# A change to a kernel

A Trainium2 kernel in raw Bass. Each change is traced through the code before it is run; then its result is given, and at the end why.

## The inputs

From the reference program:

~~~python
kernel_name = 'mk_flamingo_gated_d1_seqx_r4_f62d6f'
~~~

The reference program's inputs, by name, type and shape:

~~~text
x: float32 [16, 100, 512]
ctx_2048: float32 [16, 361, 512]
mask_BxS2_bf1: bool [16, 361]
g_xattn: float32 [1]
g_ffn: float32 [1]
L0_xattn_Wq: float32 [512, 512]
L0_xattn_Wk: float32 [512, 128]
L0_xattn_Wv: float32 [512, 128]
L0_xattn_Wo: float32 [512, 512]
L0_ffn_w_gate: float32 [2048, 512]
L0_ffn_w_up: float32 [2048, 512]
L0_ffn_w_down: float32 [512, 2048]
L0_ffn_ln_weight: float32 [2048]
~~~

## The kernel

This version passes the check below. Parts that the changes do not touch are left out, as marked.

~~~python
from contextlib import ExitStack
import concourse.bass as bass
from concourse import mybir
F32 = mybir.dt.float32
F32R = mybir.dt.float32r
BF16 = mybir.dt.bfloat16
U8 = mybir.dt.uint8
U16 = mybir.dt.uint16
ALU = mybir.AluOpType
ACT = mybir.ActivationFunctionType
AX_X = mybir.AxisListType.X
P = 128
B, SQ, D = 16, 100, 512
# ... lines 14 to 16 left out
G, HPG, DH = 4, 4, 32
H = G * HPG
HQ = HPG * SQ
# ... lines 20 to 24 left out
T = B * SQ
NT, TAIL = T // P, T % P
KT = 121
KT_AT = [0, 120, 240]
KT_USED = [120, 120, 121]
UNITS = len(KT_AT) * G
PAIRS = H // 2
ROWS_S = 3 * DH + 5
ROWS = ROWS_S + 2
XG = 4
WCH = 3 * C
QCH = 1024
QN = WCH * F // QCH
MASKED = float(2 ** 100)
ROUND = float(1.5 * 2 ** 23)
MIDDLE = 2 ** 14
LN_EPS, Q_EPS, RMS_EPS = 1e-5, 1e-5, 1e-6
ABS_EARLY = 5
ABS_AT = {2: 5, 4: 6, 6: 7, 8: 8, 10: 9, 12: 10, 14: 11}
SCORES_AT = {8 + i: (i // 4, 2 * (i % 4)) for i in range(8)}
# ... lines 45 to 63 stand in the diff
    def at(offset, name, shape, dt):
        return nc.alloc_sbuf_tensor_at(name, shape, dt, offset=offset)
    def size(shape, dt):
        n = 2 if dt == BF16 else 4
        for s in shape[1:]:
            n *= s
        return (n + 31) // 32 * 32
    def new(name, shape, dt):
        t = at(place[0], name, shape, dt)
        place[0] += size(shape, dt)
        return t
    def over(start, *specs):
        got = []
        for name, shape, dt in specs:
            got.append(at(start, name, shape, dt))
            start += size(shape, dt)
        return got, start
    ident = new("ident", [P, P], F32)
    small = new("small", [P, 224], F32)
# ... lines 83 to 87 left out
    o_t = new("o_t", [P, HPG, T], F32)
# ... lines 89 to 101 left out
    (qs_late, ks_late), r_wo = over(r_c, ("qs_late", [ROWS, G, HQ], F32R), ("ks_late", [ROWS, G, SKP], F32R))
    qs = [qs_late if i == LATE_SLOT else new(f"qs{i}", [ROWS, G, HQ], F32R) for i in range(SLOTS)]
    ks = [ks_late if i == LATE_SLOT else new(f"ks{i}", [ROWS, G, SKP], F32R) for i in range(SLOTS)]
    r_p = place[0]
    p_t = new("p_t", [KT, UNITS, HQ], F32)
# ... lines 107 to 109 left out
    (wq_f, wq_h, wq_l, xh1, abs_a0, abs_a1), e = over(
        r_w, ("wq_f", [P, C, D], F32), ("wq_h", [P, C, D], F32R), ("wq_l", [P, C, D], F32R),
        ("xh1", [P, C, HQ], F32R), ("abs_a0", [P, F], F32), ("abs_a1", [P, F], F32))
# ... lines 113 to 115 left out
    qhl, e = over(r_o, *((f"qhl{i}", [P, XG, 2, HQ], F32R) for i in range(2)))
    assert e <= r_v
    abs_b = [over(r_o + i * size([P, XG, 2, HQ], F32R), (f"abs_b{i}", [P, F], F32))[0][0] for i in range(2)]
    abs_bufs = [abs_a0, abs_a1, *abs_b]
    (xl0, xl1, xt0), e = over(r_v, ("xl0", [P, C, HQ], F32R), ("xl1", [P, C, HQ], F32R), ("xt0", [SQ, XG, D], F32))
    assert e <= r_c
    (xh0, xt1), r_x = over(r_p, ("xh0", [P, C, HQ], F32R), ("xt1", [SQ, XG, D], F32))
# ... lines 123 to 125 left out
    nm_q = new("nm_q", [SQ, 2 * H], F32R)
    nm_t = new("nm_t", [2 * H, SQ], F32R)
    row_max = [new(f"row_max{i}", [SQ, H], F32) for i in range(2)]
    inv_sum = new("inv_sum", [P, HQ], F32)
    sum_kept = new("sum_kept", [P, HQ], F32)
    log_sum = new("log_sum", [P, HQ], F32)
    assert place[0] <= nc.sbuf_usable_end
    end_all = place[0]
    (aq_f,), e = over(r_x, ("aq_f", [ROWS, G, HQ], F32))
# ... lines 135 to 138 left out
    (wo_f, wo_h, wo_l), e = over(
        r_wo, ("wo_f", [P, HPG, D], F32), ("wo_h", [P, HPG, D], F32R), ("wo_l", [P, HPG, D], F32R))
    assert e <= r_i
    (oh, ol), e = over(r_wo, ("oh", [P, HPG, P], F32R), ("ol", [P, HPG, P], F32R))
# ... lines 143 to 179 left out
    q_scratch = nc.dram_tensor("q_scratch", [B, 2, P, HQ], F32, kind="Internal").ap()
# ... lines 181 to 184 left out
    with ctx:
# ... lines 186 to 189 left out
        bank = [psum(f"bank{i}", [P, 512]) for i in range(4)]
        wide = [psum(f"wide{i}", [P, 2, 512]) for i in range(2)]
        bank4 = [wide[0][:, 0, :], wide[0][:, 1, :], wide[1][:, 0, :], wide[1][:, 1, :]]
# ... lines 193 to 195 left out
        wo_in = sem("wo_in")
# ... lines 197 to 225 left out
        s_done, s_maxed = sem("s_done"), sem("s_maxed")
        nm_split, nm_turned, nm_ready, nm_in = sem("nm_split"), sem("nm_turned"), sem("nm_ready"), sem("nm_in")
# ... lines 228 to 230 left out
        o_copied = sem("o_copied")
# ... lines 232 to 239 left out
        xd_ready, scale_step, scales_ready, c_ready = sem("xd_ready"), sem("scale_step"), sem("scales_ready"), sem("c_ready")
        ident_set = sem("ident_set")
        xq_rounded, first_turned, first_ready = sem("xq_rounded"), sem("first_turned"), sem("first_ready")
        x_whole, xq_turned = sem("x_whole"), sem("xq_turned")
        gu_done, silu_done, h_done = sem("gu_done"), sem("silu_done"), sem("h_done")
        sq_done, z_done, zmax_done = sem("sq_done"), sem("z_done"), sem("zmax_done")
        rms_step, rms_sum_set, rms_var_set, rms_set = sem("rms_step"), sem("rms_sum_set"), sem("rms_var_set"), sem("rms_set")
        qs_ready, dq_ready = sem("qs_ready"), sem("dq_ready")
        x1_kept = sem("x1_kept")
        y_rounded = sem("y_rounded")
        y_whole = [sem(f"y_whole{n}") for n in range(2)]
        y_turned = [sem(f"y_turned{n}") for n in range(2)]
        down_done, out_ready = sem("down_done"), sem("out_ready")
        out_stored = [sem(f"out_stored{i}") for i in range(2)]
        def pairs_loop(eng, first, count, step):
            with eng.Fori(0, count // 2) as i:
                for j in range(2):
                    step(i * 2 + (first + j), (first + j) % 2, i + (first + j) // 2)
        def abs_buffer(n):
# ... lines 259 to 264 stand in the diff
            for t in range(3):
                step(t, t % 2, t // 2)
            pairs_loop(eng, 3, 6, step)
            for t, rows in ((9, (P, P, P)), (10, (P, P, TAIL)), (11, (P, P, 0))):
                step(t, t % 2, t // 2, *rows)
        block = ctx.enter_context(nc.Block())
        @block.sync
        def _(sp):
            def load_x(s):
                if s >= 2:
                    sp.wait_ge(xt_done, (s - 1) * C)
                sp.dma_start(xt[s % 2][:, :, :], x[s * XG:(s + 1) * XG].rearrange("b q d -> q b d")).then_inc(x_in[s % 2], 16)
            for k in range(XG):
                sp.dma_start(xt[0][:, k, :], x[k]).then_inc(x_first[k], 16)
            for dst, src in ((ident[:, :], eye), (gate_in, gates.rearrange("(a n) -> a n", a=1).broadcast_to([P, 2])),
                             (aq_f[96:101, :, :], alibi_q), (ak_f[96:103, :, :], alibi_k), (mask_u[:, :], mask)):
                sp.dma_start(dst, src).then_inc(const_in, 16)
            sp.dma_start(wq_f[:, :, :], wq).then_inc(wq_in, 16)
            load_x(1)
# ... lines 284 to 290 left out
            def store_q(s):
                sp.wait_ge(qh_ready, (s + 1) * HPG)
                sp.wait_ge(ql_ready, (s + 1) * HPG)
# ... lines 294 to 307 left out
            def store_max(b):
                sp.wait_ge(nm_ready, b + 1)
                for part in range(2):
                    sp.dma_start(qs[b % SLOTS][ROWS_S + part:ROWS_S + part + 1, :, :].bitcast(F32).rearrange("p g (h q) -> p (g h) q", h=HPG),
                                 nm_t[H * part:H * part + H, :].bitcast(F32)).then_inc(nm_in, 16)
# ... lines 313 to 325 left out
            for b in range(B):
                if b + CT_BUFS < B:
                    load_ct(b + CT_BUFS)
                if b in QK_STEPS:
                    i = QK_STEPS[b]
                    if i == 0:
                        sp.wait_ge(mask_stored, 16)
                        sp.wait_ge(alibi_set, 6)
                        for k in range(2):
                            sp.wait_ge(q_stored[k], 16 * (B // 2))
                    sp.wait_ge(kl_ready, i + 1)
                    load_qk(i)
            def attention_step(b):
                if b == 1:
                    store_max(0)
                    sp.wait_ge(kl_ready, B)
                    load_qk(LATE_SLOT)
                elif b > 2:
                    store_max(b - 1)
# ... lines 345 to 352 stand in the diff
                for r in range(0, P, rows):
                    sp.dma_start(xb[par][r:r + rows, :], x_rows[bass.ds(t * P, rows)]).then_inc(xb_in[par], 16)
            for b in range(1, B + 1):
                attention_step(b)
                if b == 14:
                    sp.wait_ge(pv_done, 36)
                    load_xb(0, 0)
                    load_xb(1, 1)
            sp.wait_ge(quant_done, QN)
            sp.dma_start(lnw[:, :], ln_w.rearrange("(a n) -> a n", a=1).broadcast_to([P, F])).then_inc(lnw_in, 16)
            def store_out(t, par, rows=P):
                sp.wait_ge(out_ready, t + 1)
                sp.dma_start(out_rows[bass.ds(t * P, rows)], ob[par][0:rows, :]).then_inc(out_stored[par], 16)
            def turn_y(t, rows=P):
                if not (isinstance(t, int) and t == 0):
                    sp.wait_ge(down_done, t)
                for n in range(2):
                    sp.wait_ge(y_whole[n], t + 1)
                    sp.dma_start_transpose(yq[:, 8 * n:8 * n + 8, 0:rows],
# ... lines 372 to 401 left out
        def _(pool):
            def passed():
                pool.sem_inc(pool_passed, 1)
            def x_rstd(s, par, turn):
                pool.wait_ge(mv_done, (s + 1) * XG)
                passed()
                nc.gpsimd.tensor_scalar(var_eps[par][0:SQ, :], mv[par][0:SQ, 1:2 * XG:2], LN_EPS, None, ALU.add).then_inc(var_set, 1)
                pool.wait_ge(var_set, s + 1)
                nc.gpsimd.tensor_tensor(rstd[par][0:SQ, :], var_eps[par][0:SQ, :],
                                        minus_half[0:SQ, :].broadcast_to([SQ, XG]), ALU.pow).then_inc(rstd_set, 1)
# ... lines 412 to 449 left out
            def o_low(t, rows=P):
                pool.wait_ge(oh_ready, t + 1)
                for r in range(0, P, rows):
                    op = nc.gpsimd.tensor_tensor(ol[:, :, r:r + rows], o_t[:, :, bass.ds(t * P, rows)], oh[:, :, r:r + rows].bitcast(F32),
# ... lines 454 to 475 left out
            def keep_x1(t, par, turn, rows=P):
                pool.wait_ge(x1_ready, t + 1)
                if not (isinstance(t, int) and t < 2):
                    pool.wait_ge(out_stored[par], turn * 16)
                passed()
                nc.gpsimd.tensor_copy(ob[par][0:rows, :], x1[par][0:rows, :]).then_inc(x1_kept, 1)
            def ffn_step(t, par, turn, rows=P, ahead=P, ahead2=P):
# ... lines 483 to 494 left out
                keep_x1(t, par, turn, rows)
# ... lines 496 to 509 left out
        def _(act):
            def copy_high(dst, src, scale=1.0):
                return nc.scalar.activation(dst, src, ACT.Identity, scale=scale)
            def x_high(s):
                for c in range(C):
                    act.wait_ge(xt_done, s * C + (c + 1))
                    if c == 0 and s > 1:
                        act.wait_ge(q_done, (s - 1) * HPG)
                    copy_high(xh[s % 2][:, c, :], bank[c][:, 0:HQ]).then_inc(xh_ready, 1)
# ... lines 519 to 530 left out
            def q_high(s, heads):
                for h in heads:
                    act.wait_ge(q_done, s * HPG + (h + 1))
                    if h == 0 and s > 1:
                        act.wait_ge(q_stored[s % 2], 16 * XG * (s // 2))
                    copy_high(qhl[s % 2][:, :, 0, h * SQ:(h + 1) * SQ], bank4[h][:, 0:HQ].rearrange("p (b q) -> p b q", b=XG),
                              scale=float(DH) ** -0.5).then_inc(qh_ready, 1)
            def split_ctx(b):
# ... lines 539 to 541 left out
                copy_high(cth[b % 2][:, :], ct[b % CT_BUFS][:, :]).then_inc(cth_ready, 1)
            act.wait_ge(wq_in, 16)
            copy_high(wq_h[:, :, :], wq_f[:, :, :]).then_inc(wq_high, 1)
            x_high(0)
            act.wait_ge(wkv_in, 32 * C)
            copy_high(wk_h[:, :, :], wk_f[:, :, :]).then_inc(wk_high, 1)
# ... lines 548 to 566 left out
            def ctx_step(b):
                if b in ABS_AT and ABS_AT[b] + 1 < WCH:
                    load_abs(ABS_AT[b] + 1)
                if b + 1 < B:
                    split_ctx(b + 1)
                act.wait_ge(v_done, b + 1)
                copy_high(v_all[:, b, :], bank[2 + b % 2][0:KT, 0:3 * P]).then_inc(v_ready, 1)
                act.wait_ge(k_done, b + 1)
                copy_high(k_all[:, b, 0, :], bank[b % 2][:, 0:SKP]).then_inc(kh_ready, 1)
                if b == 12:
                    turned_max(0)
                if b in ABS_AT:
                    sum_abs(ABS_AT[b])
                if b == 0:
                    load_abs(ABS_EARLY)
            def exps(b, *units):
                for j in units:
                    act.wait_ge(st_done, b * UNITS + (j + 1))
                    if j % G == 0 and b > 0:
                        act.wait_ge(pv_done, b * 3 - (2 - j // G))
                    nc.scalar.activation(p_t[:, j, :], bank[j % 2][0:KT, 0:HQ], ACT.Exp).then_inc(exp_done, 1)
            def turned_max(b):
# ... lines 589 to 604 stand in the diff
            def inverse_sums(b):
                act.wait_ge(log_ready, b + 1)
                nc.scalar.activation(inv_sum[:, :], log_sum[:, :], ACT.Exp, scale=-1.0).then_inc(inv_ready, 1)
            def o_high(t, rows=P):
                if isinstance(t, int) and t < 4:
                    act.wait_ge(o_ready, O_TILES[t])
                if not (isinstance(t, int) and t == 0):
                    act.wait_ge(wo_done, t)
                for r in range(0, P, rows):
                    op = copy_high(oh[:, :, r:r + rows], o_t[:, :, bass.ds(t * P, rows)])
                op.then_inc(oh_ready, 1)
            def xq_round(t, rows=P):
                act.wait_ge(scales_ready, t + 1)
                if isinstance(t, int) and t == 1:
                    act.wait_ge(first_turned, 1)
                elif not (isinstance(t, int) and t == 0):
                    act.wait_ge(x_whole, t - 1)
                nc.scalar.activation(xq_f[0:rows, :], xd[0:rows, :], ACT.Identity,
                                     bias=(round_mid if isinstance(t, int) and t == 0 else round_up)[0:rows],
                                     scale=f_s[0:rows]).then_inc(xq_rounded, 1)
            def xq_whole(t, rows=P):
                act.wait_ge(xq_rounded, t + 1)
                if not (isinstance(t, int) and t == 1):
                    act.wait_ge(xq_turned, (t - 1) * 16)
                nc.scalar.activation(x_int[0:rows, :], xq_f[0:rows, :], ACT.Identity, bias=minus_round[0:rows]).then_inc(x_whole, 1)
            def first_out():
                act.wait_ge(first_turned, 1)
                nc.scalar.activation(xq[0][:, :, :], wide[1][:, 0, :].bitcast(U16)[:, 0:C * P].rearrange("p (c n) -> p c n", c=C),
                                     ACT.Identity, bias=minus_mid).then_inc(first_ready, 1)
# ... lines 634 to 670 stand in the diff
                act.wait_ge(gu_done, t * NJ + (j + 1))
                if not (isinstance(t, int) and t == 0 and j < 2):
                    act.wait_ge(h_done, t * NJ + (j - 1))
                nc.scalar.activation(silu_g[j % 2][0:rows, :], wide[j % 2][0:rows, 0, :], ACT.Silu,
                                     scale=f_cg[par][0:rows]).then_inc(silu_done, 1)
            def square(t, n, rows):
                act.wait_ge(h_done, t * NJ + 2 * (n + 1))
                if not (isinstance(t, int) and t == 0 and n == 0):
                    act.wait_ge(sq_done, t * 2 + n)
                if n == 0 and not (isinstance(t, int) and t == 0):
                    act.wait_ge(rms_sum_set, t)
                nc.scalar.activation(sq_junk[0:rows, :], h[0:rows, F // 2 * n:F // 2 * (n + 1)], ACT.Square,
                                     accum_out=f_ssq[0:rows, n:n + 1]).then_inc(sq_done, 1)
            def y_round(t, par, n, rows=P):
                if n == 0:
                    act.wait_ge(qs_ready, t + 1)
                half = z[par][0:rows, F // 2 * n:F // 2 * (n + 1)]
                nc.scalar.activation(half, half, ACT.Identity, bias=round_up[0:rows],
                                     scale=f_qs[par][0:rows]).then_inc(y_rounded, 1)
            def y_second(t, par, rows=P):
                act.wait_ge(y_rounded, t * 2 + 2)
                if not (isinstance(t, int) and t == 0):
                    act.wait_ge(y_turned[1], t * 16)
                nc.scalar.activation(y_int[0:rows, F // 2:F], z[par][0:rows, F // 2:F], ACT.Identity,
                                     bias=minus_round[0:rows]).then_inc(y_whole[1], 1)
            nc.scalar.preload_act_table_set("silu_and_others")
            def ffn_step(t, par, turn, rows=P, ahead=P, ahead2=P):
                behind = not (isinstance(t, int) and t == 0)
                second = isinstance(t, int) and t == 1
                if behind and not second:
                    y_round(t - 1, 1 - par, 0)
                silu(t, par, 0, rows)
                if behind:
                    y_round(t - 1, 1 - par, 0 if second else 1)
                silu(t, par, 1, rows)
                if second:
                    y_round(t - 1, 1 - par, 1)
                if behind:
# ... lines 709 to 714 stand in the diff
                    o_high(t + 2, ahead2)
                silu(t, par, 2, rows)
                if ahead and behind:
                    xq_round(t + 1, ahead)
                    xq_whole(t + 1, ahead)
                silu(t, par, 3, rows)
                square(t, 0, rows)
                square(t, 1, rows)
            def square_halves(j):
                act.wait_ge(h_done, NT * NJ + (j + 1))
                if j == 0:
                    act.wait_ge(sq_done, NT * 2)
                    act.wait_ge(rms_sum_set, NT)
                c = slice(512 * j, 512 * j + 512)
                nc.scalar.activation(sq_junk[:, c], h[:, c], ACT.Square, accum_out=f_ssq[:, j:j + 1]).then_inc(half_sums, 1)
            ffn_steps(act, ffn_step)
            y_round(NT - 1, 1, 0)
            silu(NT, 0, 0)
            silu(NT, 0, 1)
# ... lines 734 to 738 left out
            nc.scalar.activation(z[0][:, 0:512], z[0][:, 0:512], ACT.Identity, bias=round_up, scale=f_qs[0]).then_inc(first_rounded, 1)
        @block.vector
        def _(dve):
# ... lines 742 to 751 left out
            def stats_x(s, par):
                if s > 0:
                    dve.wait_ge(x_in[par], 16 * ((s + 1) // 2))
                for k in range(XG):
                    if s == 0:
                        dve.wait_ge(x_first[k], 16)
                    nc.vector.bn_stats(bn6[par][0:SQ, 6 * k:6 * k + 6], xt[par][:, k, :]).then_inc(bn_done, 1)
                for k in range(XG):
                    dve.wait_ge(bn_done, XG * s + k + 1)
                    nc.vector.bn_aggr(mv[par][0:SQ, 2 * k:2 * k + 2], bn6[par][0:SQ, 6 * k:6 * k + 6]).then_inc(mv_done, 1)
            def norm_x(s, par):
                dve.wait_ge(rstd_set, s + 1)
                for k in range(XG):
                    nc.vector.tensor_scalar(xt[par][:, k, :], xt[par][:, k, :], mv[par][0:SQ, 2 * k:2 * k + 1],
                                            rstd[par][0:SQ, k:k + 1], ALU.subtract, ALU.mult).then_inc(xn_ready, 1)
            def x_low(s):
                for c in range(C):
                    dve.wait_ge(xh_ready, s * C + c + 1)
                    nc.vector.tensor_tensor(xl[s % 2][:, c, :], bank[c][:, 0:HQ], xh[s % 2][:, c, :].bitcast(F32), ALU.subtract).then_inc(xl_ready, 1)
            def q_low(s, heads):
                for h in heads:
                    dve.wait_ge(qh_ready, s * HPG + h + 1)
                    nc.vector.scalar_tensor_tensor(
                        out=qhl[s % 2][:, :, 1, h * SQ:(h + 1) * SQ], in0=bank4[h][:, 0:HQ].rearrange("p (b q) -> p b q", b=XG),
                        scalar=float(DH) ** -0.5, in1=qhl[s % 2][:, :, 0, h * SQ:(h + 1) * SQ].bitcast(F32),
# ... lines 777 to 808 left out
            def ctx_step(b):
# ... lines 810 to 812 left out
                nc.vector.tensor_tensor(k_all[:, b, 1, :], bank[b % 2][:, 0:SKP], k_all[:, b, 0, :].bitcast(F32), ALU.subtract).then_inc(kl_ready, 1)
# ... lines 814 to 816 left out
            def weight_scales():
                dve.wait_ge(w_total, 1)
                nc.vector.tensor_scalar(w_mean, wide[1][:, 1, 400:403], 1.0 / (D * F), Q_EPS, ALU.mult, ALU.max).then_inc(wstat, 1)
# ... lines 820 to 825 left out
            def largest_scores(b, u):
                dve.wait_ge(s_done, b * PAIRS + (u + 1))
                nc.vector.tensor_reduce(row_max[b % 2][:, 2 * u:2 * u + 2], wide[u % 2][0:SQ, :, 0:SK], AX_X, ALU.max).then_inc(s_maxed, 1)
            def split_max(b):
                dve.wait_ge(s_maxed, b * PAIRS + PAIRS)
                if b > 0:
                    dve.wait_ge(nm_turned, b)
                nc.vector.tensor_scalar(nm_q[:, 0:H], row_max[b % 2][:, :], -1.0, None, ALU.mult).then_inc(nm_split, 1)
                dve.wait_ge(nm_split, b * 2 + 1)
                nc.vector.scalar_tensor_tensor(out=nm_q[:, H:2 * H], in0=row_max[b % 2][:, :], scalar=-1.0,
                                               in1=nm_q[:, 0:H].bitcast(F32), op0=ALU.mult, op1=ALU.subtract).then_inc(nm_split, 1)
            def normalise(b, step):
                if step == 0:
                    dve.wait_ge(inv_ready, b + 1)
                    nc.vector.tensor_tensor(log_sum[:, :], sum_kept[:, :], inv_sum[:, :], ALU.mult).then_inc(newton_step, 1)
                elif step == 1:
                    dve.wait_ge(newton_step, b * 2 + 1)
                    nc.vector.scalar_tensor_tensor(out=log_sum[:, :], in0=log_sum[:, :], scalar=2.0, in1=inv_sum[:, :],
                                                   op0=ALU.subtract, op1=ALU.mult).then_inc(newton_step, 1)
                else:
                    dve.wait_ge(newton_step, b * 2 + 2)
                    o = o_t[:, :, bass.ds(b * SQ, SQ)]
                    nc.vector.scalar_tensor_tensor(out=o, in0=o, scalar=-1.0, in1=log_sum[:, :].rearrange("p (h q) -> p h q", h=HPG),
                                                   op0=ALU.mult, op1=ALU.mult).then_inc(o_ready, 1)
            for b in range(B):
# ... lines 851 to 853 left out
                if b in SCORES_AT:
                    old, first = SCORES_AT[b]
                    for u in range(first, first + 2):
                        largest_scores(old, u)
                if b == 11:
                    split_max(0)
            def normalise_last():
                dve.wait_ge(o_copied, B * 2)
                nc.vector.reciprocal(inv_sum[:, :], sum_kept[:, :]).then_inc(newton_step, 1)
                dve.wait_ge(newton_step, B * 2 - 1)
                o = o_t[:, :, (B - 1) * SQ:B * SQ]
                nc.vector.tensor_tensor(o, o, inv_sum[:, :].rearrange("p (h q) -> p h q", h=HPG), ALU.mult).then_inc(o_ready, 1)
            split_max(1)
            weight_sums()
            weight_scales()
            for b in range(2, B):
                for u in range(PAIRS):
                    largest_scores(b, u)
                    if b >= 3:
                        for step in NORMALISE_BEHIND.get(u, ()):
                            normalise(b - 3, step)
                split_max(b)
                if b == 10:
                    dve.wait_ge(wo_high, 1)
                    nc.vector.tensor_tensor(wo_l[:, :, :], wo_f[:, :, :], wo_h[:, :, :].bitcast(F32), ALU.subtract).then_inc(wo_low, 1)
            def residual(t, par, turn, rows=P):
                r = slice(0, rows)
                dve.wait_ge(wo_done, t + 1)
                dve.wait_ge(xb_in[par], turn * 16 + (32 if isinstance(t, int) and t == NT else 16))
                if not (isinstance(t, int) and t < 2):
                    dve.wait_ge(x1_kept, t - 1)
                product = wide[t][:, t, :] if isinstance(t, int) and t < 2 else bank[0][:, :]
                nc.vector.scalar_tensor_tensor(out=x1[par][r, :], in0=product[r, :], scalar=gate_t[r, 0:1], in1=xb[par][r, :],
                                               op0=ALU.mult, op1=ALU.add).then_inc(x1_ready, 1)
            def x1_stats(t, par, rows=P):
                dve.wait_ge(x1_ready, t + 1)
                nc.vector.bn_stats(f_bn[0:rows], x1[par][0:rows, :]).then_inc(ln_step, 1)
            def x1_mean_var(t, rows=P):
                dve.wait_ge(ln_step, t * 2 + 1)
                dve.sem_inc(dve_passed, 1)
                nc.vector.bn_aggr(f_mv[0:rows], f_bn[0:rows]).then_inc(ln_step, 1)
            def center(t, par, rows=P):
                r = slice(0, rows)
# ... lines 897 to 919 left out
            def by_up(t, j, rows=P):
# ... lines 921 to 925 left out
                nc.vector.tensor_tensor(h[r, 512 * j:512 * j + 512], silu_g[j % 2][r, :], wide[j % 2][r, 1, :], ALU.mult).then_inc(h_done, 1)
# ... lines 927 to 952 left out
            def second_sublayer(t, par, rows=P):
# ... lines 954 to 956 left out
                nc.vector.scalar_tensor_tensor(out=ob[par][r, :], in0=bank[1][r, :], scalar=f_dq[par][r], in1=ob[par][r, :],
                                               op0=ALU.mult, op1=ALU.add).then_inc(out_ready, 1)
            def ffn_step(t, par, turn, rows=P, ahead=P, ahead2=P):
# ... lines 960 to 964 left out
                if ahead and not first:
                    residual(t + 1, 1 - par, (t + 1) // 2 if isinstance(t, int) else turn + par, ahead)
# ... lines 967 to 991 left out
            nc.vector.tensor_copy(ident_b[:, :], ident[:, :]).then_inc(ident_set, 1)
# ... lines 993 to 997 left out
            for step in range(3):
                normalise(B - 3, step)
# ... lines 1000 to 1002 left out
            for step in range(3):
                normalise(B - 2, step)
# ... lines 1005 to 1016 left out
            def halves_joined():
# ... lines 1018 to 1022 left out
                nc.vector.tensor_tensor(f_ssq[:, 0:1], f_half[:, 0:1], bank[3][:, 0:1], ALU.add).then_inc(half_sums, 1)
                nc.vector.tensor_tensor(f_zm, f_half[:, 1:2], bank[3][:, 1:2], ALU.max).then_inc(rms_step, 1)
# ... lines 1025 to 1044 left out
        def _(pe):
# ... lines 1046 to 1053 left out
            def turn_x(s):
                for c in range(C):
                    for k in range(XG):
# ... lines 1057 to 1060 left out
                        mm = nc.tensor.transpose(bank[c][:, k * SQ:(k + 1) * SQ], xt[s % 2][:, k, c * P:(c + 1) * P], ident[0:SQ, 0:SQ])
                    mm.then_inc(xt_done, 1)
            def project_q(s, heads):
# ... lines 1064 to 1066 left out
                for h in heads:
                    if s > 0:
                        pe.wait_ge(ql_ready, HPG * (s - 1) + h + 1)
                    cs = slice(h * P, (h + 1) * P)
                    three_pass(bank4[h][:, 0:HQ], [((wq_h[:, c, cs], wq_l[:, c, cs]), (xh[s % 2][:, c, :], xl[s % 2][:, c, :]))
# ... lines 1072 to 1079 left out
            def ctx_step(b):
# ... lines 1081 to 1084 left out
                for kt, k0 in enumerate(KT_AT):
                    for c in range(C):
                        mm = nc.tensor.matmul(bank[2 + b % 2][0:KT, kt * P:(kt + 1) * P], tile[:, c * SK + k0:c * SK + k0 + KT],
                                              wv_f[:, c, :], start=(c == 0), stop=(c == C - 1))
                mm.then_inc(v_done, 1)
                pe.wait_ge(ctl_ready, b + 1)
                if b >= 2:
                    pe.wait_ge(kl_ready, b - 1)
                three_pass(bank[b % 2][:, 0:SKP], [((wk_h[:, c, :], wk_l[:, c, :]),
                                                    (cth[b % 2][:, c * SK:c * SK + SKP], ctl[b % 2][:, c * SK:c * SK + SKP]))
                                                   for c in range(C)]).then_inc(k_done, 1)
            def weight_totals():
                pe.wait_ge(wstat, 1)
                pe.wait_ge(s_maxed, 2 * PAIRS)
                nc.tensor.matmul(wide[1][:, 1, 400:403], ones_all[:, :], w_sum, start=True, stop=True).then_inc(w_total, 1)
            def scores(b, u):
                if u == 0:
                    pe.wait_ge(qk_in[b % SLOTS], qk_count(b))
                if b == 2 and u == 1:
# ... lines 1104 to 1111 stand in the diff
                                          ks[b % SLOTS][0:ROWS_S, g, :], start=True, stop=True)
                mm.then_inc(s_done, 1)
            def scores_t(b, j):
                kt, g = divmod(j, G)
                if j == 0:
                    pe.wait_ge(nm_in, b * 32 + 32)
                    if b == 0:
                        pe.wait_ge(v_ready, B)
                        pe.wait_ge(kl_ready, B)
                if b > 0 or j > 1:
                    pe.wait_ge(exp_done, b * UNITS + (j - 1))
                nc.tensor.matmul(bank[j % 2][0:KT, 0:HQ], ks[b % SLOTS][:, g, KT_AT[kt]:KT_AT[kt] + KT], qs[b % SLOTS][:, g, :],
                                 start=True, stop=True).then_inc(st_done, 1)
# ... lines 1125 to 1132 stand in the diff
                for g in range(G):
                    mm = nc.tensor.matmul(bank[3][32 * g:32 * g + 32, 0:HQ], ones_keys[0:n, :], p_t[0:n, kt * G + g, :],
                                          start=(kt == 0), stop=(kt == 2), tile_position=(0, 32 * g))
# ... lines 1136 to 1142 stand in the diff
                        continue
                    if kind == "t":
# ... lines 1145 to 1151 stand in the diff
            for b in range(B):
                ctx_step(b)
                if b == 12:
                    turn_maxima(0)
                if b in SCORES_AT:
                    new, first = SCORES_AT[b]
                    for u in range(first, first + 2):
                        scores(new, u)
            for u in range(PAIRS):
                if u > 0:
                    behind(1, u)
            weight_totals()
            for b in range(2, B):
                for u in range(PAIRS):
                    scores(b, u)
                    behind(b, u)
            def attention_out(t, rows=P):
                pe.wait_ge(ol_ready, t + 1)
                if isinstance(t, int) and t == 0:
                    pe.wait_ge(wo_low, 1)
                    pe.wait_ge(s_maxed, B * PAIRS)
                elif isinstance(t, int) and t == 1:
                    pe.wait_ge(s_maxed, B * PAIRS)
                else:
                    pe.wait_ge(x1_ready, t)
                dst = wide[t][:, t, :] if isinstance(t, int) and t < 2 else bank[0][:, :]
                three_pass(dst[0:rows, :], [((oh[:, h, 0:rows], ol[:, h, 0:rows]), (wo_h[:, h, :], wo_l[:, h, :]))
                                                for h in range(HPG)]).then_inc(wo_done, 1)
            def first_turn_xq():
                pe.wait_ge(xq_rounded, 1)
                pe.wait_ge(nm_ready, B)
                pe.wait_ge(ident_set, 1)
                dst = wide[1][:, 0, :].bitcast(BF16)
# ... lines 1185 to 1188 left out
            def gate_up(t, par, blocks, rows=P):
                for j in blocks:
                    if j == 0 and isinstance(t, int) and t == 0:
                        pe.wait_ge(first_ready, 1)
                    elif j == 0:
# ... lines 1194 to 1196 left out
                    for m in range(2):
                        for c in range(C):
                            mm = nc.tensor.matmul(wide[j % 2][0:rows, m, :], xq[par][:, c, 0:rows],
                                                  w_q[:, m * C + c, 512 * j:512 * j + 512], start=(c == 0), stop=(c == C - 1))
                    mm.then_inc(gu_done, 1)
            def down(t, n, rows=P):
                if n == 0 and not (isinstance(t, int) and t == 0):
                    pe.wait_ge(out_ready, t)
                pe.wait_ge(y_turned[n], t * 16 + 16)
                for k in range(8 * n, 8 * n + 8):
                    mm = nc.tensor.matmul(bank[1][0:rows, :], yq[:, k, 0:rows], w_q[:, 2 * C + k // 4, (k % 4) * D:(k % 4 + 1) * D],
                                          start=(k == 0), stop=(k == FC - 1))
                if n == 1:
                    mm.then_inc(down_done, 1)
            def ffn_step(t, par, turn, rows=P, ahead=P, ahead2=P):
                behind = not (isinstance(t, int) and t == 0)
                second = isinstance(t, int) and t == 1
                if second:
                    gate_up(t, par, (0, 1), rows)
                if ahead and behind:
                    attention_out(t + 1, ahead)
                if behind and not second:
                    gate_up(t, par, (0, 1), rows)
                gate_up(t, par, (2, 3), rows)
                if behind:
# ... lines 1222 to 1229 stand in the diff
            scores_t(B - 1, 5)
            values_and_sums(B - 1, 0)
            scores_t(B - 1, 6)
            scores_t(B - 1, 7)
            first_turn_xq()
            attention_out(1)
            scores_t(B - 1, 8)
            scores_t(B - 1, 9)
            values_and_sums(B - 1, 1)
            gate_up(0, 0, (0,))
            scores_t(B - 1, 10)
            scores_t(B - 1, 11)
            pe.wait_ge(x1_ready, 2)
            gate_up(0, 0, (1,))
            values_and_sums(B - 1, 2)
            def gate_up_halves(j):
                if j == 0:
                    pe.wait_ge(xq_turned, NT * 16)
                pe.wait_ge(h_done, NT * NJ + (j - 1))
                for m in range(2):
                    for c in range(C):
                        for i in range(2):
                            f0 = 512 * (j + 2 * i)
                            mm = nc.tensor.matmul(wide[j][64 * i:64 * i + 64, m, :], xq[0][:, c, 64 * i:64 * i + 64],
# ... lines 1254 to 1256 left out
            def swap_halves():
                pe.wait_ge(half_sums, 4)
                for i in range(2):
                    mm = nc.tensor.matmul(bank[3][64 * i:64 * i + 64, 0:2], ident[:, 64 - 64 * i:128 - 64 * i], f_half[:, 0:2],
                                          start=True, stop=True, tile_position=(0, 64 * i))
                mm.then_inc(halves_swapped, 1)
            def down_halves():
                pe.wait_ge(out_ready, NT)
                pe.wait_ge(halves_turned, 16)
                for k in range(8):
                    for i in range(2):
                        f = 8 * i + k
                        mm = nc.tensor.matmul(bank[1][0:TAIL, :], yq_halves[:, k, 64 * i:64 * i + 64],
# ... lines 1270 to 1279 left out
def _constants():
# ... lines 1281 to 1283 left out
    slopes = (np.float32(2.0 ** -0.5) ** np.arange(1, H + 1, dtype=np.float32)).astype(np.float32)
    m = np.repeat(slopes[:, None], SQ, 1)
    mq = (m * np.arange(SQ, dtype=np.float32)[None, :]).astype(np.float32)
# ... lines 1287 to 1291 left out
    return rows_q.reshape(5, G, HQ), rows_k.reshape(7, G, SKP), np.eye(P, dtype=np.float32)
def kernel(x, ctx_2048, mask_BxS2_bf1, g_xattn, g_ffn, L0_xattn_Wq, L0_xattn_Wk, L0_xattn_Wv, L0_xattn_Wo,
# ... lines 1294 to 1300 left out
    wq = by_chunk(L0_xattn_Wq).reshape(P, C, G, HPG, DH).transpose(0, 1, 3, 4, 2).reshape(P, C, D)
    wo = np.asarray(L0_xattn_Wo).reshape(G, HPG, DH, D).transpose(0, 2, 1, 3).reshape(P, HPG, D)
# ... lines 1303 to 1305 left out
    given = {
# ... lines 1307 to 1310 left out
        "wq": wq, "wk": by_chunk(L0_xattn_Wk).reshape(P, C, G, DH).transpose(0, 1, 3, 2).reshape(P, C, P), "wv": by_chunk(L0_xattn_Wv), "wo": wo,
# ... lines 1312 to 1318 left out
    out = nc.dram_tensor("out", (B, SQ, D), F32, kind="ExternalOutput").ap()
# ... lines 1320 to 1322 left out
~~~

## The check

Each version is built for the chip and then run in the instruction-level simulator with its race detector on. The run must end, and the outputs must be finite and agree with the reference within bounds. A version can fail by a data race, a semaphore race, a deadlock, NaN or inf, wrong values, a read of memory that it has not written, or a refusal by the build. The simulator fills memory that was never written with NaN and refuses most reads of bytes that still belong to an earlier tile.

## Change 1, to the kernel above

~~~diff
--- before.py
+++ after.py
@@ -45,19 +45,18 @@
 QK_STEPS = {5: 0, 9: 1, 13: 2}
 SLOTS = 4
 LATE_SLOT = 3
-STEPS = B + 2
 STORED_K = 2 * SKP * 4
 QUANT_BYTES = QCH * 2
 NORMALISE_BEHIND = {3: (0, 1), 5: (2,)}
 O_TILES = (2, 3, 4, B)
-BEHIND = {0: [("t", 2, 4), ("t", 2, 5), ("pv", 2, 0), ("turn", 1, 0), ("t", 2, 6), ("t", 2, 7)],
-          1: [("t", 2, 8)],
-          2: [("t", 2, 9), ("t", 2, 10)],
-          3: [("t", 2, 11), ("pv", 2, 1)],
-          4: [("t", 1, 0)],
-          5: [("t", 1, 1), ("t", 1, 2), ("pv", 2, 2)],
-          6: [("t", 1, 3)],
-          7: []}
+BEHIND = {0: [("t", 2, 4)],
+          1: [("t", 2, 5), ("turn", 1, 0), ("t", 2, 6)],
+          2: [("t", 2, 7)],
+          3: [("t", 2, 8), ("pv", 2, 0), ("t", 2, 9)],
+          4: [],
+          5: [("t", 2, 10), ("t", 2, 11), ("pv", 2, 1), ("t", 1, 0), ("t", 1, 1)],
+          6: [],
+          7: [("t", 1, 2), ("pv", 2, 2), ("t", 1, 3)]}
 def flamingo_block(nc, x, ctx_t, mask, gates, wq, wk, wv, wo, w_ffn, ln_w, alibi_q, alibi_k, eye, out):
     base = (nc.sbuf_base + 31) // 32 * 32
     place = [base]
@@ -259,6 +258,8 @@
             return n % 2 if n < ABS_EARLY else 2 + (n - ABS_EARLY) % 2
         def abs_count(n):
             return (n if n < ABS_EARLY else n - ABS_EARLY) // 2 + 1
+        def turned_at(b):
+            return wide[1][0:2 * H, 0, 400:400 + SQ] if b == 0 else bank[2][0:2 * H, 400:400 + SQ]
         def qk_count(b):
             return 96 * (b // SLOTS + 1)
         def ffn_steps(eng, step):
@@ -345,8 +346,8 @@
                 if 2 <= b < B - 2:
                     sp.wait_ge(st_done, (b - 1) * UNITS)
                     load_qk(b + 2)
-                if b == 8:
-                    sp.dma_start(wo_f[:, :, :], wo).then_inc(wo_in, 16)
+                if 5 <= b <= 8:
+                    sp.dma_start(wo_f[:, b - 5, :], wo[:, b - 5, :]).then_inc(wo_in, 16)
             def load_xb(t, par, rows=P):
                 if not (isinstance(t, int) and t < 2):
                     sp.wait_ge(x1_ready, t - 1)
@@ -589,16 +590,17 @@
                 act.wait_ge(nm_turned, b + 1)
                 if b > 0:
                     act.wait_ge(nm_in, b * 32)
-                copy_high(nm_t[:, :], wide[1][0:2 * H, 0, 400:400 + SQ]).then_inc(nm_ready, 1)
+                copy_high(nm_t[:, :], turned_at(b)).then_inc(nm_ready, 1)
             def keep_pv(b):
                 act.wait_ge(pv_done, b * 3 + 3)
+                nc.scalar.activation(o_t[:, :, b * SQ:(b + 1) * SQ], bank[2][:, 0:HQ].rearrange("p (h q) -> p h q", h=HPG),
+                                     ACT.Identity).then_inc(o_copied, 1)
+            def keep_sums(b):
                 if b > 0:
                     act.wait_ge(newton_step, b * 2 - 1)
                 nc.scalar.activation(sum_kept[:, :], bank[3][:, 0:HQ], ACT.Identity).then_inc(o_copied, 1)
-                nc.scalar.activation(o_t[:, :, b * SQ:(b + 1) * SQ], bank[2][:, 0:HQ].rearrange("p (h q) -> p h q", h=HPG),
-                                     ACT.Identity).then_inc(o_copied, 1)
             def log_sums(b):
-                act.wait_ge(o_copied, b * 2 + 1)
+                act.wait_ge(o_copied, b * 2 + 2)
                 if not (isinstance(b, int) and b == 0):
                     act.wait_ge(o_ready, b)
                 nc.scalar.activation(log_sum[:, :], sum_kept[:, :], ACT.Ln).then_inc(log_ready, 1)
@@ -634,37 +636,43 @@
             def attention_step(b):
                 if b >= 2:
                     exps(b - 2, 4, 5)
+                    turned_max(b - 1)
+                    exps(b - 2, 6)
                 if b >= 3:
                     log_sums(b - 3)
-                    inverse_sums(b - 3)
-                if 2 <= b <= B:
-                    turned_max(b - 1)
-                if b == B + 1:
-                    xq_round(0)
                 if b >= 2:
-                    exps(b - 2, 6, 7)
+                    exps(b - 2, 7)
                 if b == B:
                     o_high(1)
-                if b == B + 1:
-                    first_out()
+                if b >= 3:
+                    inverse_sums(b - 3)
                 if b >= 2:
                     exps(b - 2, 8, 9, 10, 11)
-                if b <= B:
-                    exps(b - 1, 0, 1, 2)
-                if 2 <= b <= B:
+                exps(b - 1, 0, 1, 2)
+                if b >= 2:
                     keep_pv(b - 2)
-                if b <= B:
-                    exps(b - 1, 3)
+                exps(b - 1, 3)
+                if b >= 2:
+                    keep_sums(b - 2)
+            def last_attention_step():
+                exps(B - 1, 4, 5)
+                log_sums(B - 2)
+                inverse_sums(B - 2)
+                xq_round(0)
+                exps(B - 1, 6, 7)
+                first_out()
+                exps(B - 1, 8, 9, 10, 11)
             for b in range(B):
                 ctx_step(b)
-            for b in range(1, STEPS):
+            for b in range(1, B + 1):
                 attention_step(b)
                 if b == 9:
-                    act.wait_ge(wo_in, 16)
+                    act.wait_ge(wo_in, 64)
                     copy_high(wo_h[:, :, :], wo_f[:, :, :]).then_inc(wo_high, 1)
                 if b == B - 2:
                     act.wait_ge(wo_low, 1)
                     o_high(0)
+            last_attention_step()
             def silu(t, par, j, rows=P):
                 if j == 0:
                     act.wait_ge(c_ready, t * 3 + 1)
@@ -709,6 +717,7 @@
                     y_second(t - 1, 1 - par)
                 else:
                     keep_pv(B - 1)
+                    keep_sums(B - 1)
                     xq_round(1)
                     xq_whole(1)
                 if ahead2:
@@ -1104,8 +1113,8 @@
                     pe.wait_ge(w_scale_set, 1)
                 if b > 0 or u > 1:
                     pe.wait_ge(s_maxed, b * PAIRS + (u - 1))
-                if b > 0 and u == 1:
-                    pe.wait_ge(nm_ready, b)
+                if b == 1 and u == 1:
+                    pe.wait_ge(nm_ready, 1)
                 for k in range(2):
                     g, h = divmod(2 * u + k, HPG)
                     mm = nc.tensor.matmul(wide[u % 2][0:SQ, k, 0:SKP], qs[b % SLOTS][0:ROWS_S, g, h * SQ:(h + 1) * SQ],
@@ -1125,8 +1134,10 @@
             def values_and_sums(b, kt):
                 n = KT_USED[kt]
                 pe.wait_ge(exp_done, b * UNITS + G * (kt + 1))
-                if kt == 0 and b > 0:
-                    pe.wait_ge(o_copied, b * 2)
+                if kt == 0:
+                    pe.wait_ge(nm_ready, min(b + 2, B))
+                    if b > 0:
+                        pe.wait_ge(o_copied, b * 2)
                 for g in range(G):
                     nc.tensor.matmul(bank[2][32 * g:32 * g + 32, 0:HQ], v_all[0:n, b, kt * P + DH * g:kt * P + DH * (g + 1)],
                                      p_t[0:n, kt * G + g, :], start=(kt == 0), stop=(kt == 2), tile_position=(0, 32 * g))
@@ -1136,7 +1147,9 @@
                 mm.then_inc(pv_done, 1)
             def turn_maxima(b):
                 pe.wait_ge(nm_split, b * 2 + 2)
-                nc.tensor.transpose(wide[1][0:2 * H, 0, 400:400 + SQ], nm_q[:, :].bitcast(F32), ident[0:SQ, 0:SQ]).then_inc(nm_turned, 1)
+                if b >= 2:
+                    pe.wait_ge(o_copied, (b - 2) * 2 + 1)
+                nc.tensor.transpose(turned_at(b), nm_q[:, :].bitcast(F32), ident[0:SQ, 0:SQ]).then_inc(nm_turned, 1)
             def behind(b, u):
                 for kind, old, n in BEHIND[u]:
                     if not 0 <= b - old < B:
@@ -1145,7 +1158,7 @@
                         scores_t(b - old, n)
                     elif kind == "pv":
                         values_and_sums(b - old, n)
-                    else:
+                    elif b > old:
                         turn_maxima(b - old)
             pe.wait_ge(wk_low, 1)
             pe.wait_ge(pads_set, 1)
@@ -1222,8 +1235,9 @@
                     down(t - 1, 0)
                     down(t - 1, 1)
             behind(B, 0)
+            behind(B, 1)
             attention_out(0)
-            for u in range(1, PAIRS):
+            for u in range(2, PAIRS):
                 behind(B, u)
             pe.wait_ge(quant_done, QN)
             scores_t(B - 1, 4)
~~~

### Trace

1. Hunks in order.
- `STEPS` is removed. `BEHIND` is reordered: `turn` goes to u=1, pv0 to u=3, pv1 to u=5, pv2 to u=7.
- New `turned_at(b)`: `wide[1]` half 0 for b=0, otherwise `bank[2][0:32, 400:500]`.
- SP: the `wo` load becomes four DMAs at b=5..8 on `wo_in`.
- ACT: `turned_max` reads `turned_at`. `keep_pv` splits into `keep_pv` (bank[2]) and `keep_sums` (bank[3]), in swapped order. `log_sums` waits for `o_copied` 2b+2.
- ACT: `attention_step` is reordered, `last_attention_step` is new, and the `wo_in` wait becomes 64.
- ACT: `keep_sums(B - 1)` is added in the FFN step.
- PE `scores`: the `nm_ready` wait remains only for b=1, u=1.
- PE `values_and_sums`: kt=0 waits for `nm_ready` min(b+2, B).
- PE `turn_maxima`: waits for `o_copied` (b-2)*2+1 and writes `turned_at`.
- PE `behind`: a turn is issued only for `b > old`.
- PE tail: `behind(B, 1)` moves ahead of `attention_out(0)`.

2. Turn count. `turn_maxima(0)` runs at ctx step 12. The old `behind(1, u)` skipped u=0, but the turn now sits at u=1, and `1 > 1` is false, so it is still skipped. Steps b=2..16 give turns 1..15. `nm_turned` and `nm_ready` both end at 16, as `first_turn_xq` needs.

3. PE order in step b, with x = b-2: s0, t(x,4); s1, t(x,5), turn(b-1), t(x,6); s2, t(x,7); s3, t(x,8), pv(x,0), t(x,9); s4; s5, t(x,10), t(x,11), pv(x,1), t(b-1,0), t(b-1,1); s6; s7, t(b-1,2), pv(x,2), t(b-1,3). The `st_done` units stay ascending. ACT order: exp 4, 5, turned_max(b-1), exp 6, log_sums(b-3), exp 7, inverse_sums(b-3), exp 8..11, exp(b-1, 0..2), keep_pv(x), exp(b-1, 3), keep_sums(x).

4. bank[2], transpose against ACT's read. Can turn(c) write while `keep_pv` reads? keep_pv(n) raises `o_copied` to 2n+1 and keep_sums(n) to 2n+2. turn(2) at step 3 waits for 1 = keep_pv(0). turn(8) waits for 13 = keep_pv(6). turn(15) waits for 27 = keep_pv(13). In each case that is the latest bank[2] reader, because pv(c-1) has not begun. turned_max(c-1) precedes keep_pv(c-2) on ACT, so that wait covers it too.

5. turn(1) has no such wait. The earlier bank[2] reader is the `v_all` copy in `ctx_step`. scores_t(0,0) at step 1, u=5, waits for `v_ready >= B`, and that is ahead of turn(1) on PE. Closed.

6. bank[2], accumulation bits. The Trainium skill, "PSUM — Partial Sum Buffer", states that a first matmul clears the written bits of the whole bank on the quadrants it touches. A transpose inside an open pv group would therefore break the group. turn(b-1) sits at u=1, after pv(b-3,2) at u=7 of the previous step and before pv(b-2,0) at u=3. No group is open there. The clear removes bits and not data, and columns 400:500 lie outside `0:HQ` = 0:400.

7. bank[2], pv against turned_max. pv(x,0) waits for `nm_ready >= x+2`, which is turned_max(x+1), the read of the turn just issued: x=0 needs 2, x=14 needs 16, x=15 needs min(17,16)=16. turned_max(b-1) ends before pv(x,0), and the next turn follows keep_pv(x). For bank[3], `o_copied >= 2x` is keep_sums(x-1). No overlap remains.

8. The removed `nm_ready` wait in `scores`. wide[1] half 0 now holds turn 0 only. scores(0, odd u) ran at ctx steps 8..11. turn(0) waits for `nm_split` 2, which follows `s_maxed` 8. scores(1,0) writes wide[0], and scores(1,1) keeps its wait on `nm_ready` 1. Later steps no longer share that bank with a turn.

9. Deadlock search, step b. turn(b-1) needs split_max(b-1), which waits for the scores of step b-1 and `nm_turned >= b-1`. turned_max(b-1) needs exps 4 and 5, whose t's precede the turn on PE, and `nm_in` 32(b-1) from store_max(b-2) in SP step b-1. exp(x,4) waits for `pv_done >= 3x-1` = pv(x-1,1). exp(x,8) waits for 3x = pv(x-1,2), from u=7 of the previous step. exp(b-1,0) waits for 3(b-1)-2 = 3x+1 = pv(x,0), at u=3. pv(x,1) needs exp 7 and pv(x,2) needs exp 11; their t's come earlier. t(b-1,3) needs exp(b-1,1), which precedes keep_pv(x). All point backwards.

10. Normalise chain. DVE runs normalise(b-3, 0 and 1) after largest(b,3), waiting for `inv_ready` b-2. inverse_sums(b-3) follows exp(x,7), whose t is at u=2. s3 waits for `s_maxed` 8b+2, and s5 waits for 8b+4 = largest(b,3), both issued before that DVE wait. t(x,9) at u=3 needs exp 7 only. log_sums(b-3) waits for 2(b-3)+2 = keep_sums(b-3), done in step b-1, and `o_ready >= b-3`, from u=5 of step b-1. keep_sums(x) waits for `newton_step` 2x-1, the `sum_kept` read of normalise(x-1, 0). No cycle.

11. `o_t` ordering. normalise(n, 2) reads the slice written by keep_pv(n). The chain runs keep_sums(n) at 2n+2, log_ready, inv_ready, newton_step. Both keeps increment `o_copied` from one in-order engine, so 2n+2 includes keep_pv(n). `normalise_last` waits for 32 = keep_sums(15), which exists in the FFN step and waits for newton 29 = normalise(14, 0). keep_sums has no `pv_done` wait of its own, but keep_pv(n) waits for 3n+3 earlier on the same queue.

12. SP store_max(b-1) in step b waits for `nm_ready >= b`. It writes the max rows of slot (b-1)%4, and t(b-1,0) waits for `nm_in` 32b. scores(b-1) reads only `0:ROWS_S`. `load_qk(b+2)` waits for `st_done` 12(b-1) = t(x,11) at u=5, and no earlier PE instruction needs that load.

13. `wo` load. Four DMAs of 16 give 64, and the wait takes the full sum, so no partial count passes it. `wo[:, h, :]` is 128 by 512 contiguous floats per row. The first write into `wo_f` is now at SP step 5, after `st_done` 48, not step 8 after 84. `wo_f` sits at `r_wo`, behind `ks_late` inside the `r_c` region. The printed `oh`/`ol` overlay is first written at b=14, after `wo_low`. The other tenants of that region are in lines left out. The printed lines show the SP already waited for `kl_ready >= B` at step 1, and `st_done` 48 follows `v_ready >= B`, so the context phase is finished at either point.

14. Tail. PE runs behind(16,0), behind(16,1) with turn(15), then attention_out(0), which needs `ol_ready` 1 from o_low(0), behind o_high(0) after ACT step 14. ACT step 16 runs o_high(1) after exp(14,7), waiting for `wo_done` 1 and `o_ready` 3. t(14,7) follows attention_out(0), and t(14,9) needs exp 7 only. inverse_sums(13) follows o_high(1), and DVE's normalise(13) comes after `ident_b`. The DVE lines around it are left out. In the old code inverse_sums(13) preceded o_high(1), but attention_out(0) waits only on `wo_low`, `s_maxed` 128 and `ol_ready`, none of which follows normalise(13). `last_attention_step` repeats the old order for b=17: exps 4, 5, log, inverse, xq_round(0), exps 6, 7, first_out, exps 8..11.

15. Legality. The transpose writes fp32 to 32 partitions, columns 400..499 of a 512-column bank, and ACT reads PSUM. `STEPS` has no other printed use.

16. Weighing. No step reaches a fault. The riskiest new access is the transpose into `bank[2]` between pv groups. It is closed by `pe.wait_ge(o_copied, (b - 2) * 2 + 1)` before it and `pe.wait_ge(nm_ready, min(b + 2, B))` after it. The earlier `wo_f` load and the DVE tail rest partly on unseen lines. The forecast is a pass.

Verdict before the run: it passes the check (chance of passing: 80 in 100).

### Result

The version passed the check. It also gave the right result on a Trainium2 chip.

## Why change 1 passed

A near version failed with a data race:

~~~text
PsumBankConflict: PSUM bank conflict (core 0): Activation READ(wide1) and the earlier PE WRITE(wide1) both use PSUM bank 6, partitions 0-31, and nothing orders them: the earlier instruction is PE instruction #588 and engine Activation is only synchronized with PE instructions through #585.
Prior Instruction I-4319 :  PE Matmult wait:S[s_maxed]>=8 out=[dt.float32@wide1_set:[[1024, 100], [1, 362]]] in=[dt.float32r@ks1_73_set:[[1448, 101], [1, 362]], dt.float32r@qs1_70_set+200:[[1600, 101], [1, 100]]] start_tensor_calc=True stop_tensor_calc=True tile_size=(128, 128) tile_position=(0, 0) 
[cut]
~~~

From that version to this one (the hunks that bear on the fault; 5 others are left out):

~~~diff
--- before.py
+++ after.py
@@ -259,4 +259,6 @@
         def abs_count(n):
             return (n if n < ABS_EARLY else n - ABS_EARLY) // 2 + 1
+        def turned_at(b):
+            return wide[1][0:2 * H, 0, 400:400 + SQ] if b == 0 else bank[2][0:2 * H, 400:400 + SQ]
         def qk_count(b):
             return 96 * (b // SLOTS + 1)
@@ -589,14 +591,15 @@
                 if b > 0:
                     act.wait_ge(nm_in, b * 32)
-                copy_high(nm_t[:, :], wide[1][0:2 * H, 0, 400:400 + SQ]).then_inc(nm_ready, 1)
+                copy_high(nm_t[:, :], turned_at(b)).then_inc(nm_ready, 1)
             def keep_pv(b):
                 act.wait_ge(pv_done, b * 3 + 3)
+                nc.scalar.activation(o_t[:, :, b * SQ:(b + 1) * SQ], bank[2][:, 0:HQ].rearrange("p (h q) -> p h q", h=HPG),
+                                     ACT.Identity).then_inc(o_copied, 1)
+            def keep_sums(b):
                 if b > 0:
                     act.wait_ge(newton_step, b * 2 - 1)
                 nc.scalar.activation(sum_kept[:, :], bank[3][:, 0:HQ], ACT.Identity).then_inc(o_copied, 1)
-                nc.scalar.activation(o_t[:, :, b * SQ:(b + 1) * SQ], bank[2][:, 0:HQ].rearrange("p (h q) -> p h q", h=HPG),
-                                     ACT.Identity).then_inc(o_copied, 1)
             def log_sums(b):
-                act.wait_ge(o_copied, b * 2 + 1)
+                act.wait_ge(o_copied, b * 2 + 2)
                 if not (isinstance(b, int) and b == 0):
                     act.wait_ge(o_ready, b)
@@ -1111,6 +1114,6 @@
                 if b > 0 or u > 1:
                     pe.wait_ge(s_maxed, b * PAIRS + (u - 1))
-                if b > 0 and u == 3:
-                    pe.wait_ge(nm_ready, b)
+                if b == 1 and u == 1:
+                    pe.wait_ge(nm_ready, 1)
                 for k in range(2):
                     g, h = divmod(2 * u + k, HPG)
@@ -1132,6 +1135,8 @@
                 n = KT_USED[kt]
                 pe.wait_ge(exp_done, b * UNITS + G * (kt + 1))
-                if kt == 0 and b > 0:
-                    pe.wait_ge(o_copied, b * 2)
+                if kt == 0:
+                    pe.wait_ge(nm_ready, min(b + 2, B))
+                    if b > 0:
+                        pe.wait_ge(o_copied, b * 2)
                 for g in range(G):
                     nc.tensor.matmul(bank[2][32 * g:32 * g + 32, 0:HQ], v_all[0:n, b, kt * P + DH * g:kt * P + DH * (g + 1)],
@@ -1143,5 +1148,7 @@
             def turn_maxima(b):
                 pe.wait_ge(nm_split, b * 2 + 2)
-                nc.tensor.transpose(wide[1][0:2 * H, 0, 400:400 + SQ], nm_q[:, :].bitcast(F32), ident[0:SQ, 0:SQ]).then_inc(nm_turned, 1)
+                if b >= 2:
+                    pe.wait_ge(o_copied, (b - 2) * 2 + 1)
+                nc.tensor.transpose(turned_at(b), nm_q[:, :].bitcast(F32), ident[0:SQ, 0:SQ]).then_inc(nm_turned, 1)
             def behind(b, u):
                 for kind, old, n in BEHIND[u]:
~~~

The tightest place is half 0 of `wide[1]`. It takes the scores of every odd `u` and still holds the turned maxima of `b == 0`. The Trainium skill, "PSUM — Partial Sum Buffer", states that two engines on one bank and quadrant collide even at disjoint columns, and the message applies the same rule to bank 6, partitions 0-31.

The message names a `scores` matmul on slot 1 (`qs1`, `ks1`) with column offset 200, so `h = 2`, an odd `u`. Its wait is `s_maxed>=8`, and `b * PAIRS + (u - 1)` is 8 at `b = 1`, `u = 1`. The Activation read is likely `turned_max(0)`. The near version guarded with `if b > 0 and u == 3`, so `scores(1, 1)` went in with no order against that read.

This version has `if b == 1 and u == 1: pe.wait_ge(nm_ready, 1)`, so the matmul follows the copy. The first kernel was protected by `b > 0 and u == 1`.

The guard can shrink to one batch because `turned_at` sends later turns to `bank[2]`. There `pe.wait_ge(o_copied, (b - 2) * 2 + 1)` puts the transpose after `keep_pv(b - 2)`, and `pe.wait_ge(nm_ready, min(b + 2, B))` holds the next value group until `turned_max` has read. A version without those two waits: not run.

The trace in hindsight. Steps 9 and 12 place `store_max(b - 1)` in SP step b for every b, while the printed lines do so for b = 1 and b > 2 only; where `store_max(1)` runs is in lines left out. Step 8 decided the case that the near run exposes: it kept `scores(1, 1)` behind `nm_ready` 1 and showed that later turns leave `wide[1]`. Steps 4, 6 and 7 closed `bank[2]`; the counts 1, 13, 27 and 2, 16, 16 recount correctly. Step 16 ranked the `bank[2]` transpose as riskiest, while the near version broke at the `wide[1]` guard of step 8. Step 13 (other tenants of the `wo_f` region) and step 14 (DVE tail around `normalise(B - 3, step)`) rested on left-out lines. The pass settles both for the checker: no race from the load at step 5 and no deadlock in the tail.

To carry over. When a schedule change moves or narrows a wait that guards a PSUM bank shared by two uses, find the first matmul that the PE issues into that bank after the write that the other engine reads, and check that the wait stands before that matmul. Check it for the trips issued in an earlier phase as well as for the steady loop.
